# A change to a kernel

A Trainium2 kernel in Tile. Each change is traced through the code before it is run; then its result is given, and at the end why.

## The inputs

The reference program's inputs, by name, type and shape:

~~~text
x: float32 [64, 32, 256]
ctx_512: float32 [64, 257, 64]
L0_xattn_Wq: float32 [256, 256]
L0_xattn_Wkv_expand: float32 [512, 64]
L0_xattn_Wout: float32 [256, 256]
L0_attn_g_norm: float32 [256]
L0_attn_Wq: float32 [256, 2048]
L0_attn_Wkv: float32 [256, 256]
L0_attn_Wout: float32 [2048, 256]
L0_attn_g_out: float32 [256]
L0_ffn_Wr: float32 [16, 256]
L0_ffn_br: float32 [16]
L0_ffn_W1: float32 [1024, 256]
L0_ffn_W2: float32 [256, 1024]
L1_xattn_Wq: float32 [2048, 256]
L1_xattn_w_kc_q: float32 [16, 128, 192]
L1_xattn_w_kc_kv: float32 [16, 128, 64]
L1_xattn_W_qr: float32 [16, 192, 64]
L1_xattn_W_kr: float32 [16, 64, 64]
L1_xattn_Wo: float32 [256, 2048]
L1_attn_Wq: float32 [16, 256, 16]
L1_attn_bq: float32 [16, 16]
L1_attn_Wk: float32 [4, 256, 16]
L1_attn_bk: float32 [4, 16]
L1_attn_Wv: float32 [4, 256, 16]
L1_attn_bv: float32 [4, 16]
L1_ffn_router_w: float32 [256, 8]
L1_ffn_gate_w: float32 [8, 256, 512]
L1_ffn_up_w: float32 [8, 256, 512]
L1_ffn_down_w: float32 [8, 512, 256]
~~~

## The kernel

This version passes the check below. Parts that the changes do not touch are left out, as marked.

~~~python
from contextlib import ExitStack
import concourse.bass as bass
import concourse.tile as tile
from concourse import mybir
from concourse._compat import with_exitstack
F32 = mybir.dt.float32
AF = mybir.ActivationFunctionType
ALU = mybir.AluOpType
AX = mybir.AxisListType
PSUM = bass.MemoryType.PSUM
P = 128
B, S, D = 64, 32, 256
NT = B * S // P
NG = NT // 4
KC = D // P
NKV, DC = 257, 64
# ... lines 17 to 20 left out
DP = D + 4
# ... lines 22 to 29 left out
def bc(ap, axis, n):
    shape = list(ap.shape)
    shape.insert(axis, n)
    return ap.unsqueeze(axis).to_broadcast(shape)
@with_exitstack
def perceiver_kernel(ctx: ExitStack, tc: tile.TileContext, a: dict, out: bass.AP):
    nc = tc.nc
    const = ctx.enter_context(tc.tile_pool(name="const", bufs=1))
# ... lines 38 to 67 left out
    for o in range(KC):
        nc.sync.dma_start(
            a_kv[0:DC, o * P : (o + 1) * P].rearrange("p (r z) -> p r z", r=4),
# ... lines 71 to 74 left out
    def load_ctxa(g):
        src_ = a["ctxa"].rearrange("d (t c) -> d t c", c=P)[:, 4 * g : 4 * g + 4, :]
        nc.sync.dma_start(ctxa[0:DC, 4 * g : 4 * g + 4, :], src_)
        nc.sync.dma_start(ctxa[DC:P, 4 * g : 4 * g + 4, 0:64], src_[:, :, 64:P])
# ... lines 79 to 92 left out
    ident = cst[:, C_ID : C_ID + P]
    blk = cst[:, C_BLK : C_BLK + P]
    m8 = cst[:, C_M8 : C_M8 + 8]
    m4 = cst[:, C_M4 : C_M4 + 4]
    caus = cst[:, C_CAUS : C_CAUS + S]
    desc = cst[:, C_DESC : C_DESC + 16]
    pad = const.tile([P, DP], F32, name="pad")
    def write_pad(n_):
        nc.vector.memset(pad, 0.0)
        nc.vector.memset(pad[:, D : D + 1], 2.0 * B * S)
        r0 = n_ * NE * P
        nc.sync.dma_start(
            srt[r0 : r0 + NE * P].rearrange("(j p) c -> p j c", p=P), bc(pad, 1, NE)
# ... lines 106 to 115 left out
    def rstd_of(mv, n, name, power=False):
        if power:
            rs = sm(f"lnr_{name}", [P, n])
            nc.gpsimd.tensor_scalar(rs, mv[:, :, 1], EPS, None, ALU.add)
            nc.gpsimd.tensor_tensor(rs, rs, mhalf[:, 0:n], ALU.pow)
            return rs
        ve = sm(f"lnv_{name}", [P, n])
        nc.vector.tensor_scalar_add(ve, mv[:, :, 1], EPS)
        sd = sm(f"lns_{name}", [P, n])
        nc.scalar.activation(sd, ve, AF.Sqrt)
        rs = sm(f"lnr_{name}", [P, n])
        nc.vector.reciprocal(rs, sd)
        return rs
# ... lines 129 to 134 left out
    def ln_scale(mv, name, twice=False, power=False):
        rs = rstd_of(mv, 4, name, power)
        if twice:
            v2 = sm(f"lnw_{name}", [P, 4, 2])
            nc.vector.tensor_tensor(v2[:, :, 1], mv[:, :, 1], rs, ALU.mult)
            nc.vector.tensor_tensor(v2[:, :, 1], v2[:, :, 1], rs, ALU.mult)
            rs2 = rstd_of(v2, 4, f"{name}b", power)
            nc.vector.tensor_tensor(rs2, rs2, rs, ALU.mult)
            rs = rs2
        sh = sm(f"lnh_{name}", [P, 4])
        nc.vector.scalar_tensor_tensor(sh, mv[:, :, 0], -1.0, rs, ALU.mult, ALU.mult)
        return rs, sh
    def ln_out(x_, rs, sh, i, name, act=False):
        y = xnp.tile([P, D], F32, tag="xn", name=f"xn_{name}_{i}")
        if act:
            nc.scalar.activation(
                y, x_, AF.Identity, scale=rs[:, i : i + 1], bias=sh[:, i : i + 1]
            )
        else:
            nc.vector.scalar_tensor_tensor(
                y,
                x_,
                rs[:, i : i + 1],
                sh[:, i : i + 1].to_broadcast([P, D]),
                ALU.mult,
                ALU.add,
            )
        return y
    def ln_group(g, name, twice=False, act=False, power=False, sign=None):
# ... lines 164 to 166 left out
        rs, sh = ln_scale(mv, f"{name}{g}", twice, power)
        return [ln_out(xs[4 * g + i], rs, sh, i, f"{name}{g}", act) for i in range(4)]
    def norm(g, part, name, mvs, lat):
        if g >= NG:
            return
        two = range(2 * (part % 2), 2 * (part % 2) + 2)
# ... lines 173 to 177 left out
        else:
            if part == 2:
                mv, rs = mvs[g]
                sh = sm(f"lnh_{name}{g}", [P, 4])
                nc.vector.scalar_tensor_tensor(sh, mv[:, :, 0], -1.0, rs, ALU.mult, ALU.mult)
                mvs[g] = rs, sh
# ... lines 184 to 186 left out
    def transposed(xn, ps, g, name, gain=None):
        xT = xtp.tile([P, KC, 512], F32, tag="xT", name=f"xT_{name}{g}")
        for k in range(KC):
            tp = ps.tile([P, 512], F32, tag="mm", name=f"tp_{name}{g}_{k}")
            for i in range(4):
                nc.tensor.transpose(
                    tp[:, i * P : (i + 1) * P], xn[i][:, k * P : (k + 1) * P], ident
                )
            if gain is None:
                nc.scalar.copy(xT[:, k, :], tp)
# ... lines 197 to 199 left out
    def transposed_part(xn, xT, ps, k, name, tag="mm"):
        tp = ps.tile([P, 512], F32, tag=tag, name=f"tp_{name}_{k}")
        for i in range(4):
            nc.tensor.transpose(tp[:, i * P : (i + 1) * P], xn[i][:, k * P : (k + 1) * P], ident)
        nc.scalar.copy(xT[:, k, :], tp)
    def softmax_rows(s_ps, t, work, name):
        s = work.tile([P, NH, S], F32, tag="s", name=f"s_{name}{t}")
        nc.vector.scalar_tensor_tensor(
# ... lines 208 to 210 left out
            bc(caus4, 1, 4),
            ALU.mult,
            ALU.add,
        )
        mx = sm(f"mx_{name}{t}", [P, NH])
        nc.vector.tensor_reduce(mx, s, AX.X, ALU.max)
        nc.gpsimd.tensor_tensor(s, s, bc(mx, 2, S), ALU.subtract)
        return s
    def heads_on_partitions(s, ps, t, work, name):
        pt = ps.tile([P, 512], F32, tag="PT", name=f"ptp_{name}{t}")
        sf = s.rearrange("p h k -> p (h k)")
        for c in range(4):
            nc.tensor.transpose(pt[:, c * P : (c + 1) * P], sf[:, c * P : (c + 1) * P], ident)
        pT = work.tile([P, 4, P], F32, tag="pT", name=f"pT_{name}{t}")
        nc.scalar.copy(pT.rearrange("p c q -> p (c q)"), pt)
        return pT
    mask2 = const.tile([P, 2], F32, name="mask2")
    nc.vector.tensor_reduce(
        mask2, m8.rearrange("p (r w) -> p w r", r=4), AX.X, ALU.add
    )
    caus4 = const.tile([P, P], F32, name="caus4")
    nc.vector.tensor_copy(caus4.rearrange("p (h k) -> p h k", h=4), bc(caus, 1, 4))
# ... lines 233 to 239 left out
    def scores(s_ps, qT, kd, i):
        for o in range(KC):
            for j in range(4):
                for r in range(4):
                    rs = slice(32 * r, 32 * r + 32)
                    nc.tensor.matmul(
                        s_ps[j * S : (j + 1) * S, r, o * 64 : (o + 1) * 64],
                        qT[rs, o, i * P + j * S : i * P + (j + 1) * S],
                        kd[rs, o % kd.shape[1], 4 * i + j].rearrange("p w k -> p (w k)"),
                        start=True,
                        stop=True,
                        tile_position=(32 * r, 32 * j),
# ... lines 252 to 264 left out
    def keys_of(g, ps, part):
# ... lines 266 to 269 left out
        for i in range(2 * part, 2 * part + 2):
# ... lines 271 to 279 left out
            nc.scalar.copy(kv[:, i, :], kv_ps)
# ... lines 281 to 290 left out
    def turn_keys(g, ps):
        kv = keys[g]
        kT_ps = ps.tile([P, 512], F32, tag="mm", name=f"kTp{g}")
        for i in range(4):
            nc.tensor.transpose(kT_ps[:, i * P : (i + 1) * P], kv[:, i, :P], ident)
# ... lines 296 to 298 left out
    with tc.tile_pool(name="wA", bufs=2) as work, tc.tile_pool(
        name="psA", bufs=1, space=PSUM
    ) as ps1, tc.tile_pool(
        name="psA2", bufs=2, space=PSUM
    ) as ps2, tc.manual_schedule(engines={mybir.EngineType.PE}):
# ... lines 304 to 311 left out
        feats, sc, vals, turned, ctxo = {}, {}, {}, {}, {}
        def group(g, part):
            if g >= NG:
                return
            if g not in feats:
                qT = work.tile([P, KC, 512], F32, tag="qT", name=f"qTa{g}")
                kd = work.tile([P, KC, 16, 2, S], F32, tag="kd", name=f"kda{g}")
                feats[g] = [qT, kd, None]
            if part == 0:
                feats[g][2] = transposed(lat.pop(g), ps2, g, "a")
            qT, kd, xT = feats[g]
            for o in range(KC):
                osl = slice(o * P, (o + 1) * P)
                if part == 1:
# ... lines 326 to 330 left out
                    nc.scalar.copy(qT[:, o, :], q_ps)
                if part == 2:
                    k_ps = ps2.tile([P, 512], F32, tag="mm", name=f"ka{g}_{o}")
                    nc.tensor.matmul(
                        k_ps,
                        a_kv[0:DC, osl],
                        ctxa[0:DC, 4 * g : 4 * g + 4, :],
# ... lines 338 to 347 left out
        def score(t):
            g, i = divmod(t, 4)
            qT, kd, _ = feats[g]
            s_ps = ps1.tile([P, 4, 512], F32, tag="S", name=f"S_a{t}")
# ... lines 352 to 355 left out
        def share(t):
            s = sc[t]
            su = sm(f"su_a{t}", [P, NH])
            nc.vector.tensor_reduce(su, s, AX.X, ALU.add)
            ri = sm(f"ri_a{t}", [P, NH])
            nc.vector.reciprocal(ri, su)
            nc.gpsimd.tensor_tensor(s, s, bc(ri, 2, S), ALU.mult)
            if t < 2:
                load_x(2 + t, su)
        def values(t):
            vd = vals[t] = work.tile([P, 4, 4, 4, NH], F32, tag="vd", name=f"vda{t}", bufs=3)
            v_ps = [ps2.tile([P, 512], F32, tag="mm", name=f"va{t}_{z}") for z in range(2)]
            for jj in range(2):
                for z in range(2):
                    zs = slice(64 * z, 64 * z + 64)
                    for r in range(4):
                        nc.tensor.matmul(
                            v_ps[z][32 * r : 32 * r + 32, jj * D : (jj + 1) * D],
                            ctxa[zs, t, jj * S : (jj + 1) * S],
                            a_kv[zs, D : 2 * D],
                            start=True,
                            stop=True,
                            tile_position=(64 * z, 32 * r),
                        )
            for z in range(2):
                for jj in range(2):
                    nc.vector.tensor_tensor(
                        vd[:, 2 * z + jj],
                        v_ps[z][:, jj * D : (jj + 1) * D].rearrange(
                            "p (c h d) -> p c h d", c=4, h=4
                        ),
                        bc(bc(m4, 2, 16), 1, 4),
                        ALU.mult,
                    )
        def gather(t):
            pT, vd = turned.pop(t), vals.pop(t)
            o_ps = ps1.tile([P, KC, P], F32, tag="o", name=f"oa{t}")
# ... lines 393 to 403 left out
            nc.scalar.copy(oT, o_ps)
# ... lines 405 to 417 left out
        def project(t):
            oT = ctxo.pop(t)
            y_ps = ps1.tile([P, D], F32, tag="o", name=f"ya{t}")
# ... lines 421 to 434 left out
        values(0)
# ... lines 436 to 445 left out
        for t in range(NT + 2):
# ... lines 447 to 450 left out
            if t + 1 < NT:
                values(t + 1)
            if t < NT:
                turned[t] = heads_on_partitions(sc.pop(t), ps1, t, work, "a")
# ... lines 455 to 469 left out
    def choose_turn(g, ps, work):
        xn = choice[g]
        xT = choice[g] = work.tile([P, KC, 512], F32, tag="xTr", name=f"xTr{g}", bufs=1)
        for k in range(KC):
            tp = ps.tile([P, 512], F32, tag="mm", name=f"tpr{g}_{k}")
            for i in range(4):
                nc.tensor.transpose(
                    tp[:, i * P : (i + 1) * P], xn[i][:, k * P : (k + 1) * P], ident
                )
            nc.scalar.copy(xT[:, k, :], tp)
        return xT
    def choose_blocks(g, ps, work):
# ... lines 482 to 493 left out
        nc.vector.tensor_tensor(lg, l_ps, bc(vec[:, V_BR : V_BR + 16], 1, 4), ALU.add)
        mx = sm(f"mxc_{g}", [P, 4])
        nc.vector.tensor_reduce(mx, lg, AX.X, ALU.max)
        nc.vector.tensor_tensor(lg, lg, bc(mx, 2, 16), ALU.subtract)
        nc.scalar.activation(lg, lg, AF.Exp)
        su = sm(f"suc_{g}", [P, 4])
        nc.vector.tensor_reduce(su, lg, AX.X, ALU.add)
        ri = sm(f"ric_{g}", [P, 4])
        nc.vector.reciprocal(ri, su)
        nc.vector.tensor_tensor(lg, lg, bc(ri, 2, 16), ALU.mult)
        mask = work.tile([P, 4, 16], F32, tag="mask", name=f"maskc{g}", bufs=1)
        choice[g] = lg, mx, mask
    def choose_best(g, work, rounds):
        lg, mx, mask = choice[g]
        for r in rounds:
            nc.vector.tensor_reduce(mx, lg, AX.X, ALU.max)
            eq = work.tile([P, 4, 16], F32, tag="eq", name=f"eqc{g}_{r}", bufs=1)
            nc.vector.tensor_tensor(eq, lg, bc(mx, 2, 16), ALU.is_equal)
            nc.vector.tensor_tensor(eq, eq, bc(desc, 1, 4), ALU.mult)
            m2 = sm(f"m2c_{g}_{r}", [P, 4])
            nc.vector.tensor_reduce(m2, eq, AX.X, ALU.max)
            one = mask
            if r:
                one = work.tile([P, 4, 16], F32, tag="one", name=f"onec{g}_{r}", bufs=1)
            nc.vector.tensor_tensor(one, eq, bc(m2, 2, 16), ALU.is_equal)
            if r < 3:
                nc.vector.scalar_tensor_tensor(lg, one, -2.0, lg, ALU.mult, ALU.add)
            if r:
                nc.vector.tensor_add(mask, mask, one)
    def choose_store(g, ps, work):
        mask = choice.pop(g)[2]
        mT_ps = ps.tile([16, 512], F32, tag="mm", name=f"mTp{g}")
        for i in range(4):
            nc.tensor.transpose(mT_ps[:, i * P : (i + 1) * P], mask[:, i, :], ident)
# ... lines 528 to 569 left out
        for name, (pattern, mult, n) in COUNTS.items():
# ... lines 571 to 580 left out
        one = const.tile([P, P], F32, name="one")
# ... lines 582 to 587 left out
    ctd = dram.tile([DC, B, NKV], F32, name="ctd")
    nad = dram.tile([P, B, 2, DC], F32, name="nad")
    lkd = dram.tile([B, DC], F32, name="lkd")
# ... lines 591 to 594 left out
    for name, col in (("cosN", C_COSN), ("sinN", C_SINN)):
        tab = const.tile([P, 2, DC], F32, name=name)
        for c, p0, r, k0, n_k in RUNS:
            nc.sync.dma_start(
                tab[p0 : p0 + n_k, c, :],
                a["consts"][k0 : k0 + n_k, col + r * DC : col + (r + 1) * DC],
# ... lines 601 to 604 left out
    def fetch(t, work):
# ... lines 606 to 612 left out
        na = work.tile([P, 4, 2, DC], F32, tag="rna", name=f"rna{t}", bufs=1)
# ... lines 614 to 617 left out
    def rotate(t, work):
        ct, rt, na = fetched.pop(t)
        nt = work.tile([P, 4, 2, DC], F32, tag="rnt", name=f"rnt{t}", bufs=1)
        mul = nc.gpsimd.tensor_tensor
        mul(ct, ct, bc(cosT, 1, 2), ALU.mult)
        mul(rt, rt, bc(sinT, 1, 2), ALU.mult)
        mul(ct, ct, rt, ALU.add)
# ... lines 625 to 628 left out
        mul(nt[:, :, :, 0:32], na[:, :, :, 32:64], bc(sinN[:, :, 0:32], 1, 4), ALU.mult)
        mul(nt[:, :, :, 32:64], na[:, :, :, 0:32], bc(sinN[:, :, 32:64], 1, 4), ALU.mult)
        mul(na, na, bc(cosN, 1, 4), ALU.mult)
        mul(na, na, nt, ALU.add)
        nc.sync.dma_start(nad[:, 4 * t : 4 * t + 4], na)
    with tc.tile_pool(name="wB", bufs=2) as work, tc.tile_pool(
        name="psB", bufs=1, space=PSUM
    ) as ps1, tc.tile_pool(name="psB2", bufs=2, space=PSUM) as ps2, tc.manual_schedule(
# ... lines 637 to 642 left out
    ):
        def rotate_last():
            lk, lsw, lco, lsi = (
                work.tile([B, DC], F32, name=f"last{z}", bufs=1) for z in range(4)
# ... lines 647 to 651 left out
            for tab, col in ((lco, C_COSN), (lsi, C_SINN)):
                nc.sync.dma_start(
                    tab,
                    a["consts"][LAST : LAST + 1, col + 2 * DC : col + 3 * DC].to_broadcast([B, DC]),
# ... lines 656 to 658 left out
            nc.gpsimd.tensor_tensor(lk, lk, lsw, ALU.add)
# ... lines 660 to 665 left out
        def query_part(n_):
# ... lines 667 to 685 left out
            hsl = slice(2 * h2, 2 * h2 + 2)
            nc.scalar.copy(qT[:, hsl, :], q_ps)
# ... lines 688 to 696 left out
        def similar(t):
# ... lines 698 to 700 left out
            s_ps = ps1.tile([P, 512], F32, tag="S", name=f"Sb{t}")
            ss_ps = ps1.tile([P, 512], F32, tag="W", name=f"ssb{t}", bufs=4)
# ... lines 703 to 729 left out
        def share(t):
            pT = sims[t]
            den = ps1.tile([P, 512], F32, tag="W", name=f"denb{t}", bufs=4)
# ... lines 733 to 736 left out
        def gather(t):
# ... lines 738 to 740 left out
            av = [ps1.tile([P, 512], F32, tag="W", name=f"avb{t}_{j}", bufs=4) for j in range(4)]
            for j in range(4):
                jsl = slice(j * S, (j + 1) * S)
                nc.tensor.matmul(av[j], kv[jsl, i, P:], pT[jsl, :], start=True, stop=True)
            for j in range(4):
                jsl = slice(j * S, (j + 1) * S)
# ... lines 747 to 749 left out
                else:
                    nc.scalar.copy(oT[:, :, jsl], avr)
        def project(t):
            oT = ctxo.pop(t)
            y_ps = outs[t] = ps1.tile([P, D], F32, tag="y", name=f"yb{t}")
# ... lines 755 to 760 left out
        def norm_stats(t):
            mv = sm(f"lnm_bo{t}", [P, 1, 2])
            stats(mv[:, 0, :], outs[t], f"bo{t}")
            ve = sm(f"lnv_bo{t}", [P, 1])
            nc.vector.tensor_scalar_add(ve, mv[:, :, 1], EPS)
            sd = sm(f"lns_bo{t}", [P, 1])
            nc.scalar.activation(sd, ve, AF.Sqrt)
            outs[t] = outs[t], mv, sd
        def norm_out(t):
            y_ps, mv, sd = outs.pop(t)
            rs = sm(f"lnr_bo{t}", [P, 1])
            nc.vector.reciprocal(rs, sd)
# ... lines 773 to 776 left out
            nc.vector.tensor_scalar(yn, y_ps, mv[:, 0, 0:1], rs, ALU.subtract, ALU.mult)
            nc.gpsimd.tensor_tensor(yn, yn, vec[:, V_GOUT : V_GOUT + D], ALU.mult)
            nc.gpsimd.tensor_tensor(xs[t], xs[t], yn, ALU.add)
        def load_c(z):
            for dst, key, n_ in ((c_1, "c_w1T", KC), (c_2, "c_w2T", 8)):
                src = a[key].rearrange("(k p) o -> p k o", p=P)
                h = slice(z * n_ // 2, (z + 1) * n_ // 2)
# ... lines 784 to 895 left out
    with tc.tile_pool(name="wC", bufs=2) as work, tc.tile_pool(
# ... lines 897 to 899 left out
    ):
# ... lines 901 to 906 left out
        d_kr = weight(wdp, "d_kr", [DC, NH, DC])
        nc.sync.dma_start(d_kr, a["d_kr"])
        d_rt = []
        for z in range(2):
            d_rt.append(weight(wdp, f"d_rt{z}", [DC, 8, 192]))
            nc.sync.dma_start(d_rt[z], a["d_rt"][:, 8 * z : 8 * z + 8, :])
        d_c = weight(wdp, "d_c", [P, NH, DC])
        nc.sync.dma_start(d_c, a["d_c"])
        m = w1.tile([P, KC, NH * DC], F32, name="d_m")
        n = w1.tile([P, NH // 2, D], F32, name="d_n")
        t1 = w1.tile([P, 2, NH, DC], F32, tag="t1", name="d_t1")[0:96]
        t2 = work.tile([P, NH, DC], F32, name="d_t2", bufs=1)
        zs, lkb, lkT = d_q[:, 0:8, :], d_q[:, 8, 0:P], d_q[:, 8, P:D]
        def chain_1(z, c):
            p_ps = ps2.tile([96, 8, DC], F32, tag="w", name=f"t1p{z}_{c}")
# ... lines 922 to 930 left out
        def chain_2(z):
            p_ps = ps2.tile([P, 8, DC], F32, tag="w", name=f"t2p{z}")
# ... lines 933 to 942 left out
        def chain_m(z, k):
            p_ps = ps2.tile([P, 8, DC], F32, tag="w", name=f"mp{z}_{k}")
# ... lines 945 to 952 left out
            nc.scalar.copy(m[:, k, z * 512 : (z + 1) * 512], p_ps.rearrange("p h d -> p (h d)"))
        def chain_n(r2):
# ... lines 955 to 965 left out
            nc.scalar.copy(n[:, 2 * r2 : 2 * r2 + 2, :], p_ps)
        def last_load():
            nc.vector.memset(lkb, 0.0)
            for hh in range(2):
                nc.sync.dma_start(lkb[hh * B : hh * B + B, hh * DC : hh * DC + DC], lkd)
        def last_turn():
            p_ps = ps2.tile([P, P], F32, tag="w", name="lkp")
            nc.tensor.transpose(p_ps, lkb, ident)
            nc.scalar.copy(lkT, p_ps)
        def last_out(r2):
# ... lines 976 to 980 left out
            nc.scalar.copy(zs[:, 2 * r2 : 2 * r2 + 2, :], p_ps)
# ... lines 982 to 996 left out
        def d_queries(gh, r2, ps, tag):
# ... lines 998 to 1010 left out
            nc.scalar.copy(
# ... lines 1012 to 1021 left out
        rot0 = d_context(
            0, w1.tile([P, 4, NKV], F32, name="ct_d0"), w1.tile([P, 4, 2, DC], F32, name="na_d0")
# ... lines 1024 to 1064 left out
    with mbw, wd1:
        wd.close()
        wc.close()
        wep = ctx.enter_context(tc.tile_pool(name="wep", bufs=1, side="right"))
        with tc.tile_pool(name="wD", bufs=2) as work, tc.tile_pool(
            name="psD", bufs=1, space=PSUM
        ) as ps1, tc.tile_pool(
            name="psD2", bufs=2, space=PSUM
        ) as ps2, tc.manual_schedule(engines={mybir.EngineType.PE}):
            we0 = ctx.enter_context(ExitStack())
            e_w = we0.enter_context(tc.tile_pool(name="wE0", bufs=2, side="right"))
            feats = {}
# ... lines 1077 to 1079 left out
            def e_values():
                for vd_ in vd:
                    nc.gpsimd.tensor_copy(vd_[:, 0, 0, 0, 0:1], lately["p"])
                    nc.gpsimd.memset(vd_, 0.0)
                    nc.gpsimd.tensor_copy(
                        vd_.rearrange("p j c h d -> p (j c) h d")[:, :, :, NH], bc(m4, 1, 16)
                    )
            def e_bias(t):
                x4 = xs[t].rearrange("p (c h d) -> p c h d", c=4, h=4)
                bv = vec[:, V_BV : V_BV + DC].rearrange("p (c d) -> p c d", c=4)
                nc.gpsimd.tensor_tensor(x4, x4, bc(bv, 2, 4), ALU.add)
            def e_group_start(g):
                feats[g] = (
# ... lines 1093 to 1096 left out
            def e_features(g, part, o, ps, tag="mm"):
                qT, kd, xT = feats[g]
# ... lines 1099 to 1134 left out
            nc.vector.tensor_reduce(of4, ident.rearrange("p (z k) -> p z k", k=4), AX.X, ALU.add)
            nc.vector.tensor_reduce(
                maskj, of4.rearrange("p (r j) -> p j r", r=4)[:, 0:4], AX.X, ALU.add
# ... lines 1138 to 1142 left out
            def last_part(t, o_ps):
                for r in range(4):
                    rs = slice(32 * r, 32 * r + 32)
                    nc.tensor.matmul(
                        o_ps[rs, 1, 0:S],
                        plast[t % 3][rs, :],
                        ident[rs, rs],
                        start=True,
                        stop=True,
                        tile_position=(32 * r, 32 * r),
                    )
                lastT[t] = work.tile([P, 4, S], F32, tag="lT", name=f"lT{t}")
                nc.vector.tensor_tensor(
                    lastT[t], bc(o_ps[:, 1, 0:S], 1, 4), bc(maskj, 2, S), ALU.mult
                )
            def rotated(t):
                last_keys(t)
                rot[t] = d_context(
                    t,
                    work.tile([P, 4, NKV], F32, tag="ct", name=f"ct{t}", bufs=3),
                    work.tile([P, 4, 2, DC], F32, tag="na", name=f"na{t}", bufs=3),
                )
            def query_part(gh, r2):
                if r2 == 0:
                    queries[gh] = work.tile([P, 8, 8, S], F32, tag="qT", name=f"qTd{gh}")
                d_queries(gh, r2, ps1, "mm")
            def score(b):
# ... lines 1170 to 1172 left out
                for u in range(2):
                    s_ps = ps2.tile([P, 2, 512], F32, tag="S", name=f"Sd{b}_{u}")
                    for hh in range(2):
                        hs = slice(64 * hh, 64 * hh + 64)
# ... lines 1177 to 1184 left out
                    nc.vector.tensor_reduce(nm, s_ps[:, :, :NKV], AX.X, ALU.max, negate=True)
# ... lines 1186 to 1197 left out
                    nc.vector.tensor_tensor(pp, pp, bc(rd, 2, NKV), ALU.mult)
# ... lines 1199 to 1206 left out
            def turn(b):
                pT = work.tile([P, 2, 512], F32, tag="pT", name=f"pTd{b}")
                for c in range(2):
                    pt = ps2.tile([P, 512], F32, tag="PT", name=f"pt{b}_{c}")
                    for u in range(2):
                        for hh in range(2):
                            nc.tensor.transpose(
                                pt[:, hh * 256 + u * P : hh * 256 + u * P + P],
                                probs[b][:, u, hh, c * P : (c + 1) * P],
                                ident,
                            )
                    if c == 0 or b % 4 > 0:
                        nc.scalar.copy(pT[:, c, :], pt)
                    else:
                        nc.vector.tensor_copy(pT[:, c, :], pt)
                o_ps = ps1.tile([P, 2, 256], F32, tag="o", name=f"od{b}")
# ... lines 1223 to 1244 left out
            def project(t):
                co = ctxo.pop(t)
                y_ps = ps1.tile([P, D], F32, tag="mm", name=f"yd{t}")
# ... lines 1248 to 1263 left out
            for g in range(1, NG):
# ... lines 1265 to 1268 left out
                def half(k, g=g):
                    if k == 0:
                        latT[g] = xtp.tile([P, KC, 512], F32, tag="xT", name=f"xT_d{g}")
                    transposed_part(lat[g], latT[g], ps1, k, f"d{g}")
# ... lines 1273 to 1280 left out
            for z, b_ in enumerate((51, 55, 56, 58, 59)):
                steps[b_] = lambda z=z: (
                    transposed_part(lat["e"], feats[0][2], ps1, z, "e0")
                    if z < KC
                    else e_features(0, z // KC, z % KC, ps1)
                )
            for b in range(NB + 2):
# ... lines 1288 to 1301 left out
                elif b == NB:
                    last_part(NT - 1, ps1.tile([P, 2, 256], F32, tag="o", name="odl"))
                if b == 40:
                    nc.gpsimd.tensor_tensor(e_bk, bc(e_b[:, 1], 2, 2), bc(mask2, 1, KC), ALU.mult)
                if b == 16:
# ... lines 1307 to 1330 left out
                    e_v = wep.tile([P, KC, DC], F32, name="e_v")
                    nc.sync.dma_start(e_v, a["e_wv"].rearrange("(k p) o -> p k o", p=P))
# ... lines 1333 to 1367 left out
    def route_scale(ts):
# ... lines 1369 to 1371 left out
        rs = rstd_of(mv, n_, f"f{ts[0]}", True)
        nc.gpsimd.tensor_copy(sc2[:, :n_, 0], rs)
        nc.gpsimd.tensor_tensor(rs, rs, mv[:, :, 0], ALU.mult)
        nc.gpsimd.tensor_scalar(sc2[:, :n_, 1], rs, -1.0, None, ALU.mult)
# ... lines 1376 to 1385 left out
    def route_turn(ts, work, ps, tags):
# ... lines 1387 to 1391 left out
        for k0 in range(0, KC, ks):
            tp = ps.tile([P, ks, n_ * P], F32, tag=tags[k0], name=f"tpf{ts[0]}_{k0}")
            for k in range(ks):
                for i in range(n_):
                    nc.tensor.transpose(
                        tp[:, k, i * P : (i + 1) * P],
                        xn[i][:, (k0 + k) * P : (k0 + k + 1) * P],
                        ident,
                    )
            nc.scalar.copy(xT[:, k0 : k0 + ks, :], tp)
    def route(ts, ps, tag):
# ... lines 1403 to 1419 left out
        nc.vector.tensor_reduce(mx, rt, AX.X, ALU.max)
        nc.vector.tensor_tensor(rt, rt, bc(mx, 2, NE), ALU.is_equal)
        nc.vector.tensor_tensor(rt, rt, bc(desc[:, 0:NE], 1, n_), ALU.mult)
        m2 = sm(f"m2f_{t0}", [P, n_])
        nc.vector.tensor_reduce(m2, rt, AX.X, ALU.max)
        nc.vector.tensor_tensor(oh[:, t0 : t0 + n_, :], rt, bc(m2, 2, NE), ALU.is_equal)
# ... lines 1426 to 1428 left out
    def places(ts, ps, tag):
        n_ = len(ts)
        gs = slice(ts[0], ts[0] + n_)
# ... lines 1432 to 1439 left out
        nc.vector.tensor_tensor(
            sl, rank.rearrange("p (t e) -> p t e", e=NE), bc(base, 1, n_), ALU.add
# ... lines 1442 to 1444 left out
        nc.vector.tensor_reduce(slf, sl, AX.X, ALU.add)
# ... lines 1446 to 1458 left out
    EARLY = (10, 12, 14, NT)
    FIRST = [0] + [(P * n_ - NE * (P - 1) + P - 1) // P for n_ in EARLY[:3]] + [NS]
    def give_out(n_tok, ps, tag):
        last, z = n_tok == NT, EARLY.index(n_tok)
        n = FIRST[z + 1] - FIRST[z]
        cnt = ps.tile([P, NE], F32, tag=tag, name=f"cnt{n_tok}")
        nc.tensor.matmul(cnt, one, cum[:, n_tok, :], start=True, stop=True)
        n_t = w1.tile([P, NE, NT], F32, tag="n_t", name=f"n_t{n_tok}")
        nc.vector.tensor_tensor(
            n_t, bc(cnt, 2, NT), bc(n128 if last else n128e, 1, NE), ALU.is_gt
        )
        left = w1.tile([P, NE], F32, tag="left", name=f"left{n_tok}")
        nc.vector.tensor_reduce(left, n_t, AX.X, ALU.add)
        if n_tok > EARLY[0]:
            nc.vector.tensor_sub(left, left, done)
        upto = w1.tile([P, NE], F32, tag="upto", name=f"upto{n_tok}")
        nc.vector.tensor_tensor_scan(upto, one[:, 0:NE], left, 0.0, ALU.mult, ALU.add)
        L = NE - 1
        te = w1.tile([P, n, L], F32, tag="te", name=f"te{n_tok}")
        nc.vector.tensor_tensor(
            te, bc(ntile[:, 0:n], 2, L), bc(upto[:, 0:L], 1, n), ALU.is_ge
        )
        tef = w1.tile([P, n], F32, tag="tef", name=f"tef{n_tok}")
        nc.vector.tensor_reduce(tef, te, AX.X, ALU.add)
        tei = w1.tile([P, n], I32, name=f"tei{n_tok}")
        nc.vector.tensor_scalar_mul(tef, tef, float(FE))
        nc.vector.tensor_copy(tei, tef)
        step = w1.tile([P, L], F32, tag="step", name=f"step{n_tok}")
        nc.vector.tensor_scalar(step, left[:, 0:L], -1.0, float(NT), ALU.mult, ALU.add)
        if n_tok > EARLY[0]:
            nc.vector.tensor_sub(step, step, done[:, 0:L])
            nc.vector.tensor_add(step, step, done[:, 1:NE])
        nc.vector.tensor_tensor(te, te, bc(step, 1, n), ALU.mult)
        row = w1.tile([P, n], F32, tag="row", name=f"row{n_tok}")
        nc.vector.tensor_reduce(row, te, AX.X, ALU.add)
        nc.vector.tensor_add(row, row, ntile[:, 0:n])
        if n_tok > EARLY[0]:
            nc.vector.tensor_scalar(row, row, done[:, 0:1], float(P), ALU.add, ALU.mult)
        else:
            nc.vector.tensor_scalar_mul(row, row, float(P))
        rowi = w1.tile([P, n], I32, name=f"rowi{n_tok}")
        nc.vector.tensor_copy(rowi, row)
        if not last:
            nc.vector.tensor_scalar(upto, upto, float(n), 0.0, ALU.subtract, ALU.max)
            nc.vector.tensor_sub(left, left, upto)
            nc.vector.tensor_scalar_max(left, left, 0.0)
            nc.vector.tensor_add(done, done, left)
        return rowi, tei
    with tc.tile_pool(name="wE", bufs=2) as work, tc.tile_pool(
        name="psE", bufs=1, space=PSUM
    ) as ps1, tc.manual_schedule(
        engines={
            mybir.EngineType.PE,
            mybir.EngineType.DVE,
            mybir.EngineType.Activation,
        }
    ):
        ps2 = ps1
        s_banks = ExitStack()
        ps_s = s_banks.enter_context(tc.tile_pool(name="psES", bufs=1, space=PSUM))
        sc, turned, mvs = {}, {}, {}
        lat[1] = lat["e1"]
        def group(g, part):
            if g >= NG or part == 3:
                return []
            if part == 0:
                e_group_start(g)
                return [
                    lambda k=k: transposed_part(lat[g], feats[g][2], ps2, k, f"e{g}")
                    for k in range(KC)
                ]
            return [lambda o=o: e_features(g, part, o, ps2) for o in range(KC)]
        def bias(g, part):
            for i in range(2 * part, 2 * part + 2):
                e_bias(4 * g + i)
        def score(t):
            g, i = divmod(t, 4)
            qT, kd, xT = feats[g]
            s_ps = ps_s.tile([P, 4, 512], F32, tag="S", name=f"S_e{t}")
            scores(s_ps, qT, kd, i)
# ... lines 1539 to 1558 stand in the diff
                dst = vd[t % 3][rs].rearrange("p j c h d -> p (j c) h d")[:, :, r, :NH]
                src = v_ps[rs].rearrange("p j (c d) -> p (j c) d", c=4)
                if r == 0:
                    nc.vector.tensor_copy(dst, src)
                else:
                    nc.scalar.copy(dst, src)
        def gather(t):
            pT = turned.pop(t)
            o_ps = ps1.tile([P, NH, NH + 1], F32, tag="o", name=f"oe{t}")
            for c in range(4):
                for j in range(4):
                    nc.tensor.matmul(
                        o_ps[j * S : (j + 1) * S, 4 * c : 4 * c + 4, :],
                        pT[:, c, j * S : (j + 1) * S],
                        vd[t % 3][:, j, c].rearrange("p h d -> p (h d)"),
                        start=True,
                        stop=True,
                    )
            ri = sm(f"ri_e{t}", [P, NH])
            nc.vector.reciprocal(ri, o_ps[:, :, NH])
            on = work.tile([P, D], F32, tag="on", name=f"one{t}", bufs=1)
            nc.vector.tensor_tensor(
                on.rearrange("p (h d) -> p h d", h=NH), o_ps[:, :, :NH], bc(ri, 2, 16), ALU.mult
            )
            nc.gpsimd.tensor_tensor(xs[t], xs[t], on, ALU.add)
        R = ROUTED
        steps_n = {6: R[0], 8: R[1], 10: R[2], 11: R[3], 13: R[4]}
        steps_r = {7: R[0], 9: R[1], 11: R[2], 12: R[3], 14: R[4]}
        steps_p = {8: R[0], 10: R[1], 11: R[2], 12: R[3], 14: R[4]}
        sends = {9: (0, 1), 10: (2, 3), 11: (4, 5), 12: (6, 7), 13: (8, 9)}
        def router_parts(t):
            fns = []
            if t in steps_r:
                fns.append(lambda: route(steps_r[t], ps2, "mm"))
            if t in (11, 12, 14):
                fns += 2 * [lambda: None]
            if t in steps_p:
                fns.append(lambda: places(steps_p[t], ps2, "mm"))
            return fns
        landed = mybir.DependencyInfo(mybir.DependencyClass.Sync, mybir.DependencyReason.DATA)
        rows_of, made = {}, {}
        table = {}
        def give(n_tok, ps, tag):
            table[EARLY.index(n_tok)] = give_out(n_tok, ps, tag)
        def level(j):
            return sum(j >= f for f in FIRST[1:4])
        def load_rows(j):
            z = level(j)
            rowi = table[z][0]
            r = work.tile([P, DP], F32, tag="r", name=f"r{j}", bufs=7)
            row = nc.sync.value_load(
                rowi[0:1, j - FIRST[z] : j - FIRST[z] + 1], min_val=0, max_val=NR - P
            )
            ld = nc.sync.dma_start(r, srt[bass.ds(row, P), :]).ins
            for d in sent:
                tc.add_manual_dep(ld, d.name, landed, reason="rows of any token")
            loads.append(ld)
            rows_of[j] = [r]
        def rows_norm(j):
            r = rows_of[j][0]
            xn = work.tile([P, D], F32, tag="xn", name=f"xns{j}")
            nc.vector.tensor_scalar(
                xn, r[:, :D], r[:, D + 2 : D + 3], r[:, D + 3 : D + 4], ALU.mult, ALU.add
            )
            ti = work.tile([P, 1], mybir.dt.uint32, tag="ti", name=f"ti{j}", bufs=4)
            nc.vector.tensor_copy(ti, r[:, D : D + 1])
            rows_of[j] += [ti, xn]
        def rows_turn(j):
            xn = rows_of[j].pop()
            tp = ps1.tile([P, KC, P], F32, tag=next(banks["a"]), name=f"tps{j}")
            for k in range(KC):
                nc.tensor.transpose(tp[:, k, :], xn[:, k * P : (k + 1) * P], ident)
            xT = work.tile([P, KC, P], F32, tag="xTs", name=f"xTs{j}")
            nc.scalar.copy(xT, tp)
            rows_of[j].append(xT)
# ... lines 1634 to 1639 stand in the diff
        score(1)
        power(0)
        place_values(0, v_ps.pop(0))
        for o in range(KC):
            e_features(1, 1, o, ps1, ("mm", "o")[o])
        for t in range(NT - 1):
            parts = group(t // 4 + 1, t % 4) if t > 1 else []
            parts += router_parts(t)
            if t == EARLY[0] + 3:
                parts += 3 * [lambda: None] + [lambda: give(EARLY[0], ps2, "mm")]
# ... lines 1650 to 1655 stand in the diff
                send(t_)
            for fn in parts[:1]:
                fn()
            if t > 0:
                gather(t - 1)
            load_piece()
            for t_ in sends.get(t, ())[1:]:
                send(t_)
            for fn in parts[1:2]:
# ... lines 1665 to 1671 stand in the diff
            turned[t] = heads_on_partitions(sc.pop(t), ps1, t, work, "e")
            for fn in parts[3:]:
                fn()
            if t in steps_n:
                route_turn(steps_n[t], work, ps2, ("mm", "o"))
            place_values(t + 1, v_ps.pop(t + 1))
            load_piece()
            norm(t // 4 + 2, t % 4, "e", mvs, lat)
            if t % 4 in (0, 3) and 0 < (t + 1) // 4 < NG - 1:
                bias((t + 1) // 4 + 1, t % 4 == 0)
            if 0 < t:
                route_stats(t - 1)
            load_piece()
            if t == EARLY[0] + 3:
                for j in range(FIRST[1]):
                    load_rows(j)
        s_banks.close()
        ps_gu = s_banks.enter_context(tc.tile_pool(name="psF", bufs=2, space=PSUM))
        banks = {"a": iter(("v", "PT") * 99), "b": iter(("mm", "o") * 99)}
        def gate_up(j, z, xT, off):
            pp = ps_gu.tile([P, 512], F32, tag="gu"[z], name=f"{'gu'[z]}s{j}")
            for k in range(KC):
                nc.tensor.matmul(
                    pp,
                    xT[:, k, :],
                    fw[:, bass.ds(off + (z * 1024 + k * 512), 512)],
                    start=(k == 0),
                    stop=(k == KC - 1),
                )
            return pp
        def turn_hidden(j, h):
            tp = ps1.tile([P, 4, P], F32, tag=next(banks["a"]), name=f"tph{j}")
            for c in range(4):
                nc.tensor.transpose(tp[:, c, :], h[:, c * P : (c + 1) * P], ident)
            hT = work.tile([P, 4, P], F32, tag="pT", name=f"hTs{j}")
            nc.vector.tensor_copy(hT, tp)
            return hT
        def down(j, r, ti, off, hT):
            y_ps = ps1.tile([P, D], F32, tag=next(banks["b"]), name=f"ys{j}")
            for c in range(4):
                nc.tensor.matmul(
                    y_ps,
                    hT[:, c, :],
                    fw[:, bass.ds(off + (2048 + c * D), D)],
                    start=(c == 0),
                    stop=(c == 3),
                )
            o = work.tile([P, D], F32, tag="o", name=f"os{j}", bufs=3)
            nc.vector.scalar_tensor_tensor(
                o, y_ps, r[:, D + 1 : D + 2], r[:, :D], ALU.mult, ALU.add
            )
            nc.gpsimd.indirect_dma_start(
                out=out,
                out_offset=bass.IndirectOffsetOnAxis(ap=ti, axis=0),
                in_=o,
                in_offset=None,
                bounds_check=B * S - 1,
                oob_is_err=False,
            )
        p12, p14 = ROUTED[-2], ROUTED[-1]
        def mm():
            return ps1, next(banks["b"])
        def loads_to(j):
            for j_ in range(len(rows_of) + len(gone), min(j, NS)):
                load_rows(j_)
        def norms_to(j):
            for j_ in range(len(normed), min(j, NS)):
                normed.append(j_)
                rows_norm(j_)
        gone, normed = [], []
        def gate(j):
            z = level(j)
            off = nc.tensor.value_load(
                table[z][1][0:1, j - FIRST[z] : j - FIRST[z] + 1],
                min_val=0,
                max_val=(NE - 1) * FE,
            )
            made[j] = [off, gate_up(j, 0, rows_of[j][2], off)]
        def up(j):
            made[j].append(gate_up(j, 1, rows_of[j][2], made[j][0]))
# ... lines 1752 to 1765 left out
        turned[NT - 1] = heads_on_partitions(sc.pop(NT - 1), ps1, NT - 1, work, "e")
# ... lines 1767 to 1817 left out
def _constants(np):
# ... lines 1819 to 1827 left out
    inv = f(1.0) / np.power(f(10000.0), np.arange(0, DC, 2, dtype=f) / f(DC), dtype=f)
# ... lines 1829 to 1831 left out
    sin[:, : DC // 2] *= -1
# ... lines 1833 to 1835 left out
    pad = np.zeros((1, DC), f)
    c[:86, C_COSN : C_COSN + 192] = np.concatenate([cos, pad]).reshape(86, 192)
    c[:86, C_SINN : C_SINN + 192] = np.concatenate([sin, pad]).reshape(86, 192)
# ... lines 1839 to 1843 left out
def kernel(**inputs):
# ... lines 1845 to 1854 left out
    vecs[:, V_BV : V_BV + DC] = i["L1_attn_bv"].reshape(1, DC)
# ... lines 1856 to 1858 left out
    ctxn = np.zeros((B, NKV + 1, DC), dt)
    ctxn[:, :NKV] = ctx
    arrays = {
# ... lines 1862 to 1865 left out
        "ctxa": ctx[:, :S, :].transpose(2, 0, 1).reshape(DC, B * S),
# ... lines 1867 to 1884 left out
        "e_wk": i["L1_attn_Wk"].transpose(1, 0, 2).reshape(D, DC),
        "e_wv": i["L1_attn_Wv"].transpose(1, 0, 2).reshape(D, DC),
# ... lines 1887 to 1901 left out
~~~

## The check

Each version is built for the chip and then run in the instruction-level simulator with its race detector on. The run must end, and the outputs must be finite and agree with the reference within bounds. A version can fail by a data race, a semaphore race, a deadlock, NaN or inf, wrong values, a read of memory that it has not written, or a refusal by the build. The simulator fills memory that was never written with NaN and refuses most reads of bytes that still belong to an earlier tile. Tile gives a tile its slot at its first write; tiles of one tag take their slots in the order in which the code first writes them, while other ready work may be reordered; a deadlock over slots is found when the kernel is built.

## Change 1, to the kernel above

~~~diff
--- before.py
+++ after.py
@@ -1539,20 +1539,38 @@
             sc[t] = softmax_rows(s_ps, t, work, "e")
         def power(t):
             nc.scalar.activation(sc[t], sc[t], AF.Exp)
+        to4 = work.tile([P, 4, S], F32, name="to4", bufs=1)
+        nc.vector.tensor_reduce(
+            to4[:, 0, :], ident.rearrange("p (j k) -> p k j", j=4), AX.X, ALU.add
+        )
+        for r in range(1, 4):
+            nc.vector.tensor_copy(to4[:, r, :], to4[:, 0, :])
         def values(t):
             g, i = divmod(t, 4)
-            v_ps = ps1.tile([P, 4, DC], F32, tag="v", name=f"ve{t}")
+            v_ps = ps1.tile([P, 8, DC], F32, tag="v", name=f"ve{t}")
+            for k in range(KC):
+                nc.tensor.matmul(
+                    v_ps[:, 4, :],
+                    feats[g][2][:, k, i * P : (i + 1) * P],
+                    e_v[:, k, :],
+                    start=(k == 0),
+                    stop=(k == KC - 1),
+                )
+            vs = work.tile([P, DC], F32, tag="vs", name=f"vs{t}")
+            nc.scalar.copy(vs, v_ps[:, 4, :])
+            return v_ps, vs
+        def copies(v_ps, vs):
             for j in range(4):
-                for k in range(KC):
-                    for r in range(4):
-                        nc.tensor.matmul(
-                            v_ps[32 * r : 32 * r + 32, j, :],
-                            feats[g][2][:, k, i * P + j * S : i * P + (j + 1) * S],
-                            e_v[:, k, :],
-                            start=(k == 0),
-                            stop=(k == KC - 1),
-                        )
-            return v_ps
+                rs = slice(32 * j, 32 * j + 32)
+                nc.tensor.matmul(
+                    v_ps[:, j, :],
+                    to4[rs].rearrange("p r k -> p (r k)"),
+                    vs[rs],
+                    start=True,
+                    stop=True,
+                    tile_position=(32 * j, 0),
+                )
+            return v_ps[:, 0:4, :]
         def place_values(t, v_ps):
             for r in range(4):
                 rs = slice(32 * r, 32 * r + 32)
@@ -1634,6 +1652,7 @@
         v_ps = {}
         score(0)
         v_ps[0] = values(0)
+        v_ps[0] = copies(*v_ps[0])
         e_group_start(1)
         for k in range(KC):
             transposed_part(lat[1], feats[1][2], ps1, k, "e1", ("mm", "o")[k])
@@ -1650,6 +1669,7 @@
             if t > 0:
                 score(t + 1)
             load_piece()
+            v_ps[t + 1] = values(t + 1)
             if t in steps_n and t % 4 > 0:
                 route_norm(steps_n[t])
             for t_ in sends.get(t, ())[:1]:
@@ -1665,7 +1685,7 @@
                 fn()
             if t in steps_n and t % 4 == 0:
                 route_norm(steps_n[t])
-            v_ps[t + 1] = values(t + 1)
+            v_ps[t + 1] = copies(*v_ps[t + 1])
             for fn in parts[2:3]:
                 fn()
             power(t + 1)
~~~

### Trace

1. The hunks, in order.
 - Hunk 1a adds `to4`, an SBUF tile [P, 4, S] F32 (512 bytes per partition, `bufs=1`), written by one DVE reduce of `ident` and three DVE copies.
 - Hunk 1b widens `v_ps`, tag "v" of `ps1`, from [P, 4, DC] to [P, 8, DC]. `values` now makes two K=128 matmuls into column block 4, and a ScalarE copy to the new `vs` [P, DC] (tag "vs", `work`, two slots).
 - Hunk 1c adds `copies`: four K=32 matmuls, `tile_position=(32 * j, 0)`, into column blocks 0 to 3, returning `v_ps[:, 0:4, :]`.
 - Hunk 2 calls `copies(*v_ps[0])` in the prologue.
 - Hunk 3 moves `values(t + 1)` up, before `route_norm`, the first sends and `gather(t - 1)`.
 - Hunk 4 puts `copies(*v_ps[t + 1])` where `values(t + 1)` stood.

2. Contents of `to4`. The reduce views `ident` as "p (j k) -> p k j" with j=4, k=32. For partition p it gives `to4[p, 0, k]` = sum over j of ident[p, 32j+k], which is 1 when p % 32 == k and 0 otherwise. The output [128, 32] matches `to4[:, 0, :]`. The loop over `range(1, 4)` fills r = 1, 2, 3, so all 128 columns are written before the first `copies`. Both operands are in SBUF and start at partition 0. This closes.

3. Do the new matmuls give the old values? Old: `v_ps[32r+s, j, :]` held the value row of token i*P + 32j + s, repeated for r = 0..3. New first stage: `feats[g][2][:, k, i * P : (i + 1) * P]` is [128, 128] and `e_v[:, k, :]` is [128, 64], so block 4 holds token 32j+s on partition 32j+s, summed over k = 0, 1. New second stage for j=2: lhsT is `to4[64:96]` as [32, 128], rhs is `vs[64:96]`, [32, 64]. Output partition 32r+k gets the sum over p of to4[p, r, k] * vs[p], which is vs[64+k]. That equals the old content, and `place_values` receives shape [128, 4, 64] as before. Values agree if the writes land.

4. Size of `v_ps`. 8 * 64 * 4 = 2048 bytes, exactly one bank. The old 1024 bytes were padded to one bank anyway, so the bank count of `ps1` stays. Each matmul writes 64 columns inside that one bank. Blocks 5 to 7 are never written, and neither `vs` nor `v_ps[:, 0:4, :]` reads them. Closed.

5. Accumulation bits. Block 4 uses `start=(k == 0)` then accumulates. Could a `start=True` of `copies` clear bits while that sum is open? `copies` needs `vs`, written by `nc.scalar.copy(vs, v_ps[:, 4, :])` after k=1, so the sum is finished. Each `copies` matmul is a whole group by itself, and clearing bits leaves data in place, so j=1 does not damage j=0's columns through the bits. Closed.

6. Are the four `copies` matmuls apart from each other in the array and in PSUM? For j = 0, 1, 2, 3 the positions are (0, 0), (32, 0), (64, 0), (96, 0): four different row tiles, each 32 rows by 128 columns. The outputs are `v_ps[:, 0, :]`, `v_ps[:, 1, :]`, `v_ps[:, 2, :]`, `v_ps[:, 3, :]`: byte offsets 0, 256, 512, 768 of the same 2048-byte bank, all on partitions 0 to 127, hence on all four quadrants. The Trainium skill's page "PSUM — Partial Sum Buffer" states that different row tiles cannot access one bank at the same time, that software must synchronise them, and that two such writes into one bank × quadrant raise `PSUM_COLLISION`; disjoint columns do not help.

7. Does something order j=0 before j=1? The loop body is one `nc.tensor.matmul`; no other engine's instruction stands between two trips. All four read `to4` and `vs`, both complete before j=0 starts. Their output columns are disjoint, so no data dependence joins them. Tile gives two TensorE instructions in one bank queue order only, which is not enough across row tiles. The Trainium skill's page "TensorE: Matmul & The Clock Gate" says matmuls of distinct row groups run concurrently, with starts about 4 ns apart. With 64 columns to stream, j=1 is writing the bank while j=0 still does. Order of completion does not remove the overlap.

8. Comparison with nearby code, to test the reading. In `scores`, row tile r writes `s_ps[..., r, ...]` of a [P, 4, 512] tile, so each row tile has its own bank. In phase A `values`, row tile 64*z writes `v_ps[z]`, a PSUM tile of its own. `last_part` shares a bank among row tiles, yet writes `o_ps[rs, ...]`, so each r has its own quadrant. The old `values` used the full K=128 with column tiles only. `copies` is the one form here with four row tiles in one bank and the same quadrants. The suspicion stands: a PSUM bank conflict, first in the prologue at `copies(*v_ps[0])`, j=0 against j=1.

9. The moved `values(t + 1)`. Tag "v" has one slot. At t=0 the earlier user `v_ps[0]` is last read by `place_values(0, v_ps.pop(0))`, before the loop; at a middle trip, t=7, `place_values(7, ...)` stands in trip 6. Inputs: at t=3, `feats[1][2]` comes from the prologue; at t=7, `feats[2][2]` was filled by `group(2, 0)` at t=4; at t=14, `feats[3]` was filled at t=8. On PE the block follows `score(t + 1)`, and the ScalarE copy waits only for those matmuls. No cycle appears.

10. `vs` slots. With two slots, `vs15` waits for the readers of `vs13`, the `copies` matmuls of trip 12, long issued. The ScalarE read of block 4 and the first `copies` write share a bank, but the write needs `vs` and so follows the read. Closed.

11. Operand legality: `to4[rs]` and `vs[rs]` both start at partition 32j, matching row 32j; the output starts at partition 0, matching column 0. All F32, output in PSUM. Space grows by 512 + 512 bytes per partition; the total cannot be formed from the printed lines.

12. Weighing: arithmetic, slots, lifetimes and order of `values` hold. The one fault is step 6 and 7: row tiles 0, 32, 64 and 96 write one bank on the same quadrants with nothing ordering them. It is present on every schedule and arises at the first `copies`. The forecast is a PSUM bank conflict reported as a race.

Verdict before the run: it fails with a data race (chance of passing: 8 in 100).

### Result

The version failed with a data race.

~~~text
PsumBankConflict: PSUM bank conflict (core 0): PE WRITE(ve0_9410) and the earlier PE WRITE(ve0_9410) both use PSUM bank 0, partitions 0-31, and nothing orders them: the earlier instruction is PE instruction #3852 and engine PE is only synchronized with PE instructions through #3851. PSUM collision: two Tensor Engine matmuls from different row tiles (stationary operands at SBUF partitions 0 and 32, tiling mode 32x128) write the same PSUM bank quadrant (partitions 0-127 and 0-127) without ordering. The PE array runs different row tiles of one tiling mode concurrently; on trn2 this is NRT error 1004 (PSUM_COLLISION) at 4 or more fp32 columns per matmul and silently wrong sums at 1-2 columns.
Prior Instruction I-9415 :  PE Matmult wait:S[Activation_49]>=796 out=[dt.float32@ve0_9410_set:[[512, 128], [1, 64]]] in=[dt.float32@vs0_9413_set:[[64, 32], [1, 64]], dt.float32@to4_9367_set:[[128, 32], [1, 128]]] start_tensor_calc=True stop_tensor_calc=True tile_size=(32, 128) tile_position=(0, 0) 
Current Instruction I-9416 :  PE Matmult out=[dt.float32@ve0_9410_set+64:[[512, 128], [1, 64]]] in=[dt.float32@vs0_9413_set+2048:[[64, 32], [1, 64]], dt.float32@to4_9367_set+4096:[[128, 32], [1, 128]]] start_tensor_calc=True stop_tensor_calc=True tile_size=(32, 128) tile_position=(32, 0) 
~~~

## Trying a fix

Steps 6 and 7 found this fault: #3852 is j=1 of `copies(*v_ps[0])` (I-9416, row tile 32, offset 64) and its unordered predecessor is j=0 (I-9415, row tile 0), both in bank 0 of `ve0`. K=128 selection through `ident` removes the separate row tiles.

~~~diff
--- before.py
+++ after.py
@@ -1540,10 +1540,4 @@
         def power(t):
             nc.scalar.activation(sc[t], sc[t], AF.Exp)
-        to4 = work.tile([P, 4, S], F32, name="to4", bufs=1)
-        nc.vector.tensor_reduce(
-            to4[:, 0, :], ident.rearrange("p (j k) -> p k j", j=4), AX.X, ALU.add
-        )
-        for r in range(1, 4):
-            nc.vector.tensor_copy(to4[:, r, :], to4[:, 0, :])
         def values(t):
             g, i = divmod(t, 4)
@@ -1562,13 +1556,12 @@
         def copies(v_ps, vs):
             for j in range(4):
-                rs = slice(32 * j, 32 * j + 32)
-                nc.tensor.matmul(
-                    v_ps[:, j, :],
-                    to4[rs].rearrange("p r k -> p (r k)"),
-                    vs[rs],
-                    start=True,
-                    stop=True,
-                    tile_position=(32 * j, 0),
-                )
+                for r in range(4):
+                    nc.tensor.matmul(
+                        v_ps[32 * r : 32 * r + 32, j, :],
+                        ident[:, j * S : (j + 1) * S],
+                        vs,
+                        start=True,
+                        stop=True,
+                    )
             return v_ps[:, 0:4, :]
         def place_values(t, v_ps):
~~~

Each `ident` slice selects `vs[32j+s]` over all 128 rows, giving the same values. Column tiles write separate quadrants; repeated writes by one column tile share its row tile, as in the original `values`. Two products plus sixteen copies replace the original 32 matmuls. Removing `to4` saves 512 bytes per partition. The remaining risk is a later fault, hidden by the prologue failure, from moving `values(t + 1)` ahead of `gather(t - 1)`; steps 9 and 10 make that unlikely. Chance of passing: 91 in 100.

The patched version passed the check.

The run confirms that full-height selection through `ident` passes; the patched version was not run on a chip. The patch cures the fault and keeps the single value product and the early `values(t + 1)`. It gives up `to4` and takes sixteen copying matmuls for four. Four full-height matmuls with a masked `to4` would be another, untried place. In the try, "#3852 is j=1" is false: the message gives "the earlier instruction" that number, so it is j=0.

## Why change 1 failed

The deciding rule is in the Trainium skill's "PSUM — Partial Sum Buffer": different row tiles may not write one bank quadrant at the same time, and software must order them. Before the change, the full-height matmuls of `values` kept to one row tile, and their column tiles wrote separate quadrants.

A run on trn2 would meet the same fault: the page measured error 1004 at 4 or more fp32 columns per matmul, and here there are 64. The failing kernel was not run on a chip.

The trace in hindsight. The forecast was right, and steps 6 and 7 decided it. The message names the pair foreseen, j=0 against j=1 of the prologue call. It comes from the run, so the build had finished: the space left untotalled in step 11 fitted, and no deadlock over slots was found for steps 9 and 10. The first run stopped before the loop trips of those two steps; the patched version ran through them with `values(t + 1)` in its moved place and passed.

To carry over. When matmuls run in different row tiles of one tiling mode, check that each row tile writes its own PSUM bank or its own quadrants, or that a wait or an explicit drain orders the writes; disjoint columns and queue order on TensorE do not separate them.
